# A change to a kernel

A Trainium2 kernel in raw Bass. Each change is traced through the code before it is run; then its result is given, and at the end why.

## The inputs

From the reference program:

~~~python
kernel_name = 'mk_adj_ffn_d1_adj_r2_1cf44f'
~~~

The reference program's inputs, by name, type and shape:

~~~text
x: float32 [32, 256, 128]
adj: float32 [256, 256]
L0_gnn_W_lin: float32 [128, 128]
L0_gnn_W_val: float32 [128, 128]
L0_gnn_a: float32 [4, 32]
L0_gnn_W_out: float32 [128, 128]
L0_gnn_src: int32 [256]
L0_gnn_dst: int32 [256]
L0_ffn_Wr: float32 [128, 8]
L0_ffn_br: float32 [8]
L0_ffn_W1: float32 [8, 128, 256]
L0_ffn_b1: float32 [8, 256]
L0_ffn_W2: float32 [8, 256, 128]
L0_ffn_b2: float32 [8, 128]
L0_ffn_gamma: float32 [128]
L0_ffn_beta: float32 [128]
~~~

## The kernel

This version passes the check below. Parts that the changes do not touch are left out, as marked.

~~~python
import concourse.bass as bass
from concourse import mybir
from contextlib import ExitStack
def gnn_moe_program(nc, x, adj, nets, a_col, router, experts, edges_row, edges_col, br, b2, gamma, beta, out):
    f32 = mybir.dt.float32
    f32r = mybir.dt.float32r
    i32 = mybir.dt.int32
    u32 = mybir.dt.uint32
    ALU = mybir.AluOpType
    ACT = mybir.ActivationFunctionType
    AX = mybir.AxisListType
    P = 128
    B, N, D = x.shape
    C = N // P
    E = edges_row.shape[1]
    K = E // P
    H = 4
    DH = D // H
    X = br.shape[0]
    F = (experts.shape[1] // X) // 2 // P * P
    FC = F // P
    EW = F + FC + FC * D
    TOP = 2
    ROWS = B * H
    G = 2
    NP = B // G
    T = G * C
    CAPACITY = float(-(-B * N * 5 // 4 // X))
    SLOPE = 0.2
    LN_EPS = 1e-5
    LOG_EPS = 1e-8
    LOW = -1e30
    ctx = ExitStack()
    with ctx:
        def sb(name, shape, dt=f32):
            return ctx.enter_context(nc.sbuf_tensor(name, shape, dt))
        def sem(name):
            return ctx.enter_context(nc.semaphore(name))
        x_sb = sb("x_sb", [P, B * N // P * D])
        v_sb = sb("v_sb", [P, B * K * D])
        uT_sb = v_sb
        nets_sb = sb("nets_sb", [P, 3 * D])
        experts_sb = sb("experts_sb", [P, X * EW])
        gamma_sb = sb("gamma_sb", [P, D])
        beta_sb = sb("beta_sb", [P, D])
        router_sb = sb("router_sb", [P, X])
        br_sb = sb("br_sb", [B, X])
        b2_sb = sb("b2_sb", [X, D])
        adj_sb = sb("adj_sb", [P, C * N])
        a_sb = sb("a_sb", [P, 1])
        a_heads = sb("a_heads", [P, H])
        ident = sb("ident", [P, P])
        ones = sb("ones", [P, P])
# ... lines 54 to 65 left out
        before = sb("before", [P, K * E])
        rank = sb("rank", [P, K])
        place = sb("place", [P, K * E])
        placed = sb("placed", [P, K * 2 * E])
# ... lines 70 to 72 left out
        target_of = sb("target_of", [P, C * E])
        gather = sb("gather", [P, C * 2 * E], f32r)
        spread = sb("spread", [P, K * N])
        target_hot = sb("target_hot", [P, K * N])
        adj_pick = sb("adj_pick", [P, K * N])
        log_adj = sb("log_adj", [P, K])
        same = sb("same", [P, E + 1])
        start_low = sb("start_low", [P, E])
        is_last = sb("is_last", [P, E])
        stats = sb("stats", [P, 2 * T * 6])
        mean_var = sb("mean_var", [P, 2 * T * 2])
        var_eps = sb("var_eps", [P, 2 * T])
        rstd = sb("rstd", [P, 2 * T])
        shift = sb("shift", [P, 2 * C])
        z = sb("z", [P, 2 * T * D])
        z_hi = sb("z_hi", [P, 2 * T * D], f32r)
        z_lo = sb("z_lo", [P, 2 * T * D], f32r)
        gathered = sb("gathered", [P, 2 * G * 2 * E])
        q_low = sb("q_low", [P, 2 * G * E])
        act_q = sb("act_q", [P, 2 * G * E])
        av = sb("av", [P, 2 * G * K * D])
        yT = sb("yT", [P, 2 * G * N])
# ... lines 95 to 102 left out
        seg_sum = sb("seg_sum", [ROWS, E])
        attn = sb("attn", [ROWS, E])
        attn_e = sb("attn_e", [P, K * ROWS])
        route = sb("route", [B, 24 * X])
        top_i = sb("top_i", [B, 8], u32)
        small = sb("small", [B, 16])
        spread_w = sb("spread_w", [B, B * 2 * TOP])
        dense_wT = sb("dense_wT", [X, B])
        weight_bc = sb("weight_bc", [P, B * 2 * TOP])
        offsets_i = sb("offsets_i", [P, B * TOP], i32)
        b2_mix = sb("b2_mix", [P, B])
        w1_sel = sb("w1_sel", [P, 2 * G * TOP * (F + FC)])
        w2_sel = sb("w2_sel", [P, 2 * G * TOP * FC * D])
        hT = sb("hT", [P, 2 * G * TOP * FC * N])
        sT = sb("sT", [P, 2 * G * N])
        y = z
        y_gamma = q_low
        y_beta = act_q
        psum = ctx.enter_context(nc.psum_tensor("psum", [P, 8 * 512], f32))
        banks = [psum[:, n * 512:(n + 1) * 512] for n in range(8)]
        XCH = 8
        s_edges, s_nets, s_adj, s_route_in, s_experts = (sem(n) for n in (
            "s_edges", "s_nets", "s_adj", "s_route_in", "s_experts"))
        s_x = [sem(f"s_x_in{n}") for n in range(XCH)]
        s_const, s_ident, s_prep, s_prep_pe, s_prep_act = (sem(n) for n in (
            "s_const", "s_ident", "s_prep", "s_prep_pe", "s_prep_act"))
        s_stats, s_mv, s_ve, s_rstd, s_z, s_zhi, s_zlo, s_G, s_gt, s_vp, s_vs, s_lr, s_e = (
            sem(n) for n in ("s_stats", "s_mv", "s_ve", "s_rstd", "s_z", "s_zhi", "s_zlo", "s_G", "s_gt",
                             "s_vp", "s_vs", "s_lr", "s_e"))
        s_sm, s_sm_pe, s_sm_act = sem("s_sm"), sem("s_sm_pe"), sem("s_sm_act")
        s_av, s_y, s_ys, s_o, s_x1, s_shift, s_u_dve, s_u_act, s_t, s_ut = (
            sem(n) for n in ("s_av", "s_y", "s_ys", "s_o", "s_x1", "s_shift", "s_u_dve", "s_u_act", "s_t", "s_ut"))
        s_rt, s_rt_pe, s_rt_act = sem("s_rt"), sem("s_rt_pe"), sem("s_rt_act")
        s_w1, s_w2, s_h, s_gelu, s_f, s_s, s_tr, s_yn, s_yg, s_yb, s_res, s_out = (
            sem(n) for n in ("s_w1", "s_w2", "s_h", "s_gelu", "s_f", "s_s", "s_tr", "s_yn", "s_yg", "s_yb",
                             "s_res", "s_out"))
        block = ctx.enter_context(nc.Block())
        def live(n):
            return not isinstance(n, int) or 0 <= n < NP
        def turns(eng, lag, turn):
            head = max(lag + lag % 2, 2)
            for i in range(head):
                turn(i, i % 2)
            with eng.Fori(head // 2, NP // 2) as j:
                turn(2 * j, 0)
                turn(2 * j + 1, 1)
            for i in range(NP, NP + lag):
                turn(i, i % 2)
        def cut(t, b, width, at=0, n=None):
            return t[:, bass.ds(b * width + at, width if n is None else n)]
        W_LIN, W_VAL, W_OUT = (nets_sb[:, n * D:(n + 1) * D] for n in range(3))
        def layer_norm_scale(pool, n, s, done):
            var = cut(mean_var, s, 2 * T).rearrange("p (t k) -> p t k", k=2)[:, :, 1]
            nc.gpsimd.tensor_tensor(cut(var_eps, s, T), var, ln_eps[:, :], ALU.add).then_inc(s_ve, 1)
            pool.wait_ge(s_ve, done + n + 1)
            nc.gpsimd.tensor_tensor(cut(rstd, s, T), cut(var_eps, s, T), minus_half[:, :],
                                    ALU.pow).then_inc(s_rstd, 1)
        def statistics(src, s):
            for t in range(T):
                last = nc.vector.bn_stats(cut(stats, s, T * 6, t * 6, 6), src[:, t * D:(t + 1) * D])
            last.then_inc(s_stats, 1)
        def means(s):
            for t in range(T):
                last = nc.vector.bn_aggr(cut(mean_var, s, T * 2, t * 2, 2), cut(stats, s, T * 6, t * 6, 6))
            last.then_inc(s_mv, 1)
        def normed(dst, src, s, slots, done):
            for t in slots:
                last = nc.vector.tensor_scalar(dst[:, t * D:(t + 1) * D], src[:, t * D:(t + 1) * D],
# ... lines 171 to 174 left out
        def _(sp):
            step = B // XCH
            def load_x(n):
                sp.dma_start(x_sb[:, n * step * C * D:(n + 1) * step * C * D]
                             .rearrange("p (b k) -> p b k", b=step),
                             x[n * step:(n + 1) * step].rearrange("b (p c) d -> p b (c d)", p=P)
                             ).then_inc(s_x[n], 16)
            sp.dma_start(edges_row_i[:], edges_row[0].partition_broadcast(P)).then_inc(s_edges, 16)
            sp.dma_start(edges_col_i[:], edges_col).then_inc(s_edges, 16)
            load_x(0)
            sp.dma_start(nets_sb[:], nets).then_inc(s_nets, 16)
            sp.dma_start(a_sb[:], a_col).then_inc(s_nets, 16)
            sp.dma_start(adj_sb[:].rearrange("p (c m) -> p c m", c=C),
                         adj.rearrange("(p c) m -> p c m", p=P)).then_inc(s_adj, 16)
            for n in range(1, XCH):
                load_x(n)
            sp.dma_start(router_sb[:], router).then_inc(s_route_in, 16)
            sp.dma_start(br_sb[:], br.partition_broadcast(B)).then_inc(s_route_in, 16)
            sp.dma_start(b2_sb[:], b2).then_inc(s_route_in, 16)
            sp.dma_start(gamma_sb[:], gamma.partition_broadcast(P)).then_inc(s_route_in, 16)
            sp.dma_start(beta_sb[:], beta.partition_broadcast(P)).then_inc(s_route_in, 16)
            sp.dma_start(experts_sb[:], experts).then_inc(s_experts, 16)
            with sp.Fori(0, NP) as n:
                sp.wait_ge(s_res, n + 1)
                sp.dma_start(out[bass.ds(n * G, G)].rearrange("b (p c) d -> p b (c d)", p=P),
                             cut(x_sb, n, T * D).rearrange("p (b k) -> p b k", b=G)).then_inc(s_out, 16)
            sp.wait_ge(s_out, 16 * NP)
        @block.gpsimd
        def _(pool):
# ... lines 204 to 209 left out
            nc.gpsimd.iota(node_row[:].rearrange("p (c n) -> p c n", c=C), [[1, C], [C, P]], base=0,
                           channel_multiplier=0, allow_small_or_imprecise_dtypes=True).then_inc(s_const, 1)
            nc.gpsimd.memset(ones[:], 1.0).then_inc(s_const, 1)
            nc.gpsimd.memset(minus_half[:], -0.5).then_inc(s_const, 1)
            nc.gpsimd.memset(ln_eps[:], LN_EPS).then_inc(s_const, 1)
            nc.gpsimd.memset(ident[:], 0.0).then_inc(s_ident, 1)
            pool.wait_ge(s_ident, 1)
            nc.gpsimd.affine_select(out=ident[:], in_=ident[:], compare_op=ALU.not_equal, fill=1.0, base=0,
                                    pattern=[[-1, P]], channel_multiplier=1).then_inc(s_ident, 1)
            pool.wait_ge(s_const, 7)
            def turn(n, s):
                pool.wait_ge(s_mv, n + 1)
                layer_norm_scale(pool, n, s, 0)
            turns(pool, 0, turn)
            def turn(n, s):
                pool.wait_ge(s_mv, NP + n + 1)
                if not isinstance(n, int) or n >= 2:
                    pool.wait_ge(s_u_act, n - 1)
                layer_norm_scale(pool, n, s, NP)
            turns(pool, 0, turn)
            pool.wait_ge(s_route_in, 16 * 5)
            def turn(i, r):
                if live(i):
                    pool.wait_ge(s_mv, 2 * NP + i + 1)
                    layer_norm_scale(pool, i, r, 2 * NP)
                if live(i - 1):
                    n, s = i - 1, (r + 1) % 2
                    pair = [cut(t, s, T * D).rearrange("p (t d) -> p t d", t=T) for t in (y, y_gamma, y_beta)]
                    pool.wait_ge(s_yn, n + 1)
                    nc.gpsimd.tensor_tensor(pair[1], pair[0], gamma_sb[:].unsqueeze(1).to_broadcast([P, T, D]),
                                            ALU.mult).then_inc(s_yg, 1)
                    pool.wait_ge(s_yg, n + 1)
                    nc.gpsimd.tensor_tensor(pair[2], pair[1], beta_sb[:].unsqueeze(1).to_broadcast([P, T, D]),
                                            ALU.add).then_inc(s_yb, 1)
            turns(pool, 1, turn)
        @block.scalar
        def _(act):
            nc.scalar.preload_act_table_set("natural_log_exp_and_others")
            act.wait_ge(s_prep, PREP_ADJ)
            nc.scalar.activation(log_adj[:], rank[:], ACT.Ln).then_inc(s_prep_act, 1)
            def turn(i, r):
                if live(i - 2):
                    n, s = i - 2, r
                    act.wait_ge(s_z, n + 1)
                    nc.scalar.copy(cut(z_hi, s, T * D), cut(z, s, T * D)).then_inc(s_zhi, 1)
                if live(i - 3):
                    n, s = i - 3, (r + 1) % 2
                    act.wait_ge(s_G, n + 1)
                    nc.scalar.copy(cut(gathered, s, G * 2 * E), psum[:, 2 * s * 512:(2 * s + G) * 512]
                                   ).then_inc(s_gt, 1)
                if live(i - 4):
                    n, s = i - 4, r
                    act.wait_ge(s_vp, n + 1)
                    nc.scalar.mul(cut(q_low, s, G * E), banks[4 + s], SLOPE)
                    nc.scalar.copy(cut(v_sb, n, G * K * D), banks[6]).then_inc(s_vs, 1)
            turns(act, 4, turn)
            act.wait_ge(s_sm, SM_SHIFTED)
            nc.scalar.activation(expo[:], shifted[:], ACT.Exp).then_inc(s_sm_act, 1)
            def turn(i, r):
                if live(i - 2):
                    n, s = i - 2, r
                    act.wait_ge(s_y, n + 1)
                    nc.scalar.copy(cut(yT, s, G * N), banks[s]).then_inc(s_ys, 1)
                if live(i - 7):
                    n, s = i - 7, (r + 1) % 2
                    act.wait_ge(s_t, n + 1)
                    for g in range(G):
                        last = nc.scalar.activation(cut(uT_sb, n, G * N, g * N, N),
                                                    banks[4 + s][:, g * N:(g + 1) * N], ACT.Copy,
                                                    accum_out=cut(usum, n, G, g, 1))
                    last.then_inc(s_ut, 1)
                if live(i - 5):
                    n, s = i - 5, (r + 1) % 2
                    act.wait_ge(s_shift, n + 1)
                    if isinstance(i, int) and i >= NP:
                        act.wait_ge(s_t, n - 1)
                    for c in range(C):
                        t = C + c
                        last = nc.scalar.activation(cut(u, s * T + t, D), cut(x_sb, n, T * D, t * D, D),
                                                    ACT.Identity, bias=cut(shift, s, C, c, 1),
                                                    scale=cut(rstd, s, T, t, 1))
                    last.then_inc(s_u_act, 1)
            turns(act, 7, turn)
            act.wait_ge(s_rt, RT_SHIFT1)
            nc.scalar.activation(route[:, 3 * X:4 * X], route[:, 2 * X:3 * X], ACT.Exp).then_inc(s_rt_act, 1)
            act.wait_ge(s_rt, RT_SHIFT2)
            nc.scalar.activation(route[:, 9 * X:10 * X], route[:, 8 * X:9 * X], ACT.Exp).then_inc(s_rt_act, 1)
            act.wait_ge(s_rt, RT_DIFF)
            nc.scalar.activation(small[:, 8:9], small[:, 7:8], ACT.Exp).then_inc(s_rt_act, 1)
            nc.scalar.preload_act_table(ACT.Gelu)
            def choose_w1(n, s, g):
                for k in range(TOP):
                    off = nc.scalar.value_load(offsets_i[0:1, bass.ds((n * G + g) * TOP + k, 1)],
                                               min_val=0, max_val=(X - 1) * EW)
                    last = nc.scalar.copy(cut(w1_sel, (s * G + g) * TOP + k, F + FC),
                                          experts_sb[:, bass.ds(off, F + FC)])
                last.then_inc(s_w1, 1)
            act.wait_ge(s_experts, 16)
            act.wait_ge(s_rt, RT_OFFSETS)
            for g in range(G):
                choose_w1(0, 0, g)
            def turn(n, s):
                for g in range(G):
                    act.wait_ge(s_h, G * n + g + 1)
                    for k in range(TOP):
                        for c in range(FC):
                            m = (s * G + g) * TOP + k
                            last = nc.scalar.activation(
                                cut(hT, m * FC + c, N), banks[2 * g + k][:, c * N:(c + 1) * N], ACT.Gelu,
                                bias=cut(w1_sel, m, F + FC, F + c, 1))
                    last.then_inc(s_gelu, 1)
                    if live(n + 1) and not (isinstance(n, int) and n == NP - 1):
                        choose_w1(n + 1, (s + 1) % 2, g)
            for n in range(2):
                turn(n, n)
            with act.Fori(1, NP // 2 - 1) as j:
# ... lines 326 to 330 left out
        def _(dve):
            prep = [0]
            def chain(ins, s, n, hold=True):
                n[0] += 1
                ins.then_inc(s, 1)
                if hold:
                    dve.wait_ge(s, n[0])
            dve.wait_ge(s_edges, 32)
            dve.wait_ge(s_const, 7)
            chain(nc.vector.tensor_copy(edges_col_f[:], edges_col_i[:]), s_prep, prep)
# ... lines 341 to 401 left out
            def turn(i, r):
                if live(i - 1):
                    dve.wait_ge(s_stats, i)
                if live(i - 2):
                    n, s = i - 2, r
                    dve.wait_ge(s_rstd, n + 1)
                    normed(cut(z, s, T * D), cut(x_sb, n, T * D), s, range(T), s_z)
                if live(i - 1):
                    means((r + 1) % 2)
                if live(i):
                    statistics(cut(x_sb, i, T * D), r)
                if live(i - 2):
                    n, s = i - 2, r
                    dve.wait_ge(s_zhi, n + 1)
                    nc.vector.tensor_tensor(cut(z_lo, s, T * D), cut(z, s, T * D),
                                            cut(z_hi, s, T * D).bitcast(f32), ALU.subtract).then_inc(s_zlo, 1)
                if live(i - 4):
                    n, s = i - 4, r
                    dve.wait_ge(s_vs, n + 1)
                    nc.vector.tensor_tensor(cut(act_q, s, G * E), banks[4 + s], cut(q_low, s, G * E),
                                            ALU.max).then_inc(s_lr, 1)
# ... lines 423 to 489 left out
            def col(n):
                return route[:, n * X:(n + 1) * X]
            def softmax(at, out_at, src, n_act):
# ... lines 493 to 498 left out
                chain(nc.vector.tensor_scalar(col(out_at + 2), col(out_at + 1), small[:, at + 2:at + 3], None,
                                              ALU.mult), s_rt, rt)
            dve.wait_ge(s_route_in, 16 * 5)
            dve.wait_ge(s_rt_pe, 1)
            chain(nc.vector.scalar_tensor_tensor(out=col(1), in0=banks[6][0:B, 0:X], scalar=1.0 / N,
                                                 in1=br_sb[:], op0=ALU.mult, op1=ALU.add), s_rt, rt)
            softmax(0, 2, col(1), 1)
            assert rt[0] == RT_PROBS
            dve.wait_ge(s_rt_pe, 2)
            chain(nc.vector.tensor_scalar(col(5), banks[7][0:B, 0:X], float(N), None, ALU.mult), s_rt, rt)
            chain(nc.vector.reciprocal(col(6), col(5)), s_rt, rt)
# ... lines 510 to 519 left out
            chain(nc.vector.tensor_scalar(small[:, 9:10], small[:, 8:9], 1.0, None, ALU.add), s_rt, rt)
            chain(nc.vector.reciprocal(small[:, 10:11], small[:, 9:10]), s_rt, rt)
            chain(nc.vector.tensor_tensor(small[:, 11:12], small[:, 10:11], small[:, 8:9], ALU.mult), s_rt, rt)
            chain(nc.vector.tensor_scalar(small[:, 12:12 + TOP], route[:, 12 * X:12 * X + TOP], float(EW), None,
                                          ALU.mult), s_rt, rt)
            chain(nc.vector.tensor_tensor(
                spread_w[:].rearrange("p (b q) -> p b q", q=2 * TOP),
                ident[0:B, 0:B].unsqueeze(2).to_broadcast([B, B, 2 * TOP]),
                small[:, 10:10 + 2 * TOP].unsqueeze(1).to_broadcast([B, B, 2 * TOP]), ALU.mult),
                s_rt, rt, False)
            for k in range(TOP):
                chain(nc.vector.tensor_scalar(col(13 + k), count_row[0:B, 0:X],
                                              route[:, 12 * X + k:12 * X + k + 1], small[:, 10 + k:11 + k],
                                              ALU.is_equal, ALU.mult), s_rt, rt, k == TOP - 1)
            chain(nc.vector.tensor_tensor(col(15), col(13), col(14), ALU.add), s_rt, rt, False)
            assert rt[0] == RT_DENSE
            dve.wait_ge(s_rt_pe, 4)
            chain(nc.vector.tensor_copy(dense_wT[:], banks[6][0:X, 0:B]), s_rt, rt, False)
            chain(nc.vector.tensor_copy(weight_bc[:], banks[7][:, 0:B * 2 * TOP]), s_rt, rt)
            assert rt[0] == RT_TURNED
            chain(nc.vector.tensor_copy(
                offsets_i[:].rearrange("p (b k) -> p b k", k=TOP),
                weight_bc[:].rearrange("p (b q) -> p b q", q=2 * TOP)[:, :, TOP:2 * TOP]), s_rt, rt)
            assert rt[0] == RT_OFFSETS
            dve.wait_ge(s_rt_pe, 5)
            chain(nc.vector.tensor_copy(b2_mix[:], banks[6][:, 0:B]), s_rt, rt)
            dve.wait_ge(s_experts, 16)
            def turn(i, r):
                if live(i - 3):
                    dve.wait_ge(s_tr, i - 3 + 1)
                if live(i - 2):
                    n, s = i - 2, r
                    dve.wait_ge(s_f, n + 1)
                    for g in range(G):
                        last = nc.vector.scalar_tensor_tensor(
                            out=cut(sT, s * G + g, N), in0=banks[4 + s][:, g * N:(g + 1) * N],
                            scalar=cut(b2_mix, n, G, g, 1), in1=cut(uT_sb, n, G * N, g * N, N),
                            op0=ALU.add, op1=ALU.add)
                    last.then_inc(s_s, 1)
                if live(i - 3):
                    statistics(banks[6 + (r + 1) % 2], (r + 1) % 2)
                    dve.wait_ge(s_stats, 2 * NP + i - 3 + 1)
                if live(i - 5):
                    n, s = i - 5, (r + 1) % 2
                    pair = cut(x_sb, n, T * D)
                    dve.wait_ge(s_yb, n + 1)
                    nc.vector.tensor_tensor(pair, cut(y_beta, s, T * D), pair, ALU.add).then_inc(s_res, 1)
                if live(i - 3):
                    means((r + 1) % 2)
                if live(i):
                    for m in range(G * TOP):
                        off = nc.vector.value_load(offsets_i[0:1, bass.ds(i * G * TOP + m, 1)],
                                                   min_val=0, max_val=(X - 1) * EW)
                        g, k = m // TOP, m % TOP
                        last = nc.vector.tensor_scalar(
                            cut(w2_sel, r * G * TOP + m, FC * D), experts_sb[:, bass.ds(off + F + FC, FC * D)],
                            cut(weight_bc, i, G * 2 * TOP, g * 2 * TOP + k, 1), None, ALU.mult)
                    last.then_inc(s_w2, 1)
                if live(i - 3):
                    n, s = i - 3, (r + 1) % 2
                    dve.wait_ge(s_rstd, 2 * NP + n + 1)
                    normed(cut(y, s, T * D), banks[6 + s], s, range(T), s_yn)
            turns(dve, 5, turn)
        @block.tensor
        def _(pe):
            def mm(out_, lhsT, rhs, start=True, stop=True):
                return nc.tensor.matmul(out_, lhsT, rhs, start=start, stop=stop)
            pe.wait_ge(s_prep, PREP_PLACED)
# ... lines 588 to 596 left out
            pe.wait_ge(s_prep, PREP_GATHER)
            pe.wait_ge(s_adj, 16)
            for k in range(K):
                for c in range(C):
# ... lines 601 to 604 left out
            def turn(i, r):
                if live(i - 2):
                    n, s = i - 2, r
                    pe.wait_ge(s_zlo, n + 1)
                    for g in range(G):
                        for c in range(C):
                            for part in (z_hi, z_lo):
                                last = mm(banks[2 * s + g], cut(part, s * T + g * C + c, D),
                                          cut(gather, c, 2 * E),
                                          c == 0 and part is z_hi, c == C - 1 and part is z_lo)
                    last.then_inc(s_G, 1)
                if live(i - 3):
                    n, s = i - 3, (r + 1) % 2
                    pe.wait_ge(s_gt, n + 1)
                    for g in range(G):
                        mm(banks[4 + s][:, g * E:(g + 1) * E], W_LIN, cut(gathered, s * G + g, 2 * E, 0, E))
                    if not isinstance(n, int) or n >= 1:
                        pe.wait_ge(s_vs, n)
                    for g in range(G):
                        for k in range(K):
                            last = mm(banks[6][:, (g * K + k) * D:(g * K + k + 1) * D],
                                      cut(gathered, s * G + g, 2 * E, E + k * P, P), W_VAL)
                    last.then_inc(s_vp, 1)
                if live(i - 4):
                    n, s = i - 4, r
                    pe.wait_ge(s_lr, n + 1)
                    for m in range(G * K):
                        last = mm(cut(banks[7], n, G * K * H, m * H, H), cut(act_q, s * G * K + m, P), a_heads[:])
                    last.then_inc(s_e, 1)
# ... lines 634 to 644 left out
            def turn(i, r):
                if live(i - 6):
                    n, s = i - 6, r
                    pe.wait_ge(s_u_dve, n + 1)
                    pe.wait_ge(s_u_act, n + 1)
                    for t in range(T):
                        last = nc.tensor.transpose(banks[4 + s][:, t * P:(t + 1) * P],
                                                   cut(u, s * T + t, D), ident[:])
                    last.then_inc(s_t, 1)
                if live(i - 1):
                    n, s = i - 1, (r + 1) % 2
                    pe.wait_ge(s_av, n + 1)
                    for g in range(G):
                        for k in range(K):
                            last = mm(banks[s][:, g * N:(g + 1) * N], cut(av, (s * G + g) * K + k, D),
                                      cut(spread, k, N), k == 0, k == K - 1)
                    last.then_inc(s_y, 1)
                if live(i - 2):
                    n, s = i - 2, r
                    pe.wait_ge(s_ys, n + 1)
                    if isinstance(n, int) and n == NP - 1:
                        pe.wait_ge(s_x1, n - 1)
                    for t in range(T):
                        last = mm(banks[2 + s][:, t * D:(t + 1) * D], cut(yT, s * T + t, P), W_OUT)
                    last.then_inc(s_o, 1)
            turns(pe, 6, turn)
            pe.wait_ge(s_route_in, 16 * 5)
            pe.wait_ge(s_ut, NP)
            mm(banks[6][0:B, 0:X], usum[:], router_sb[:]).then_inc(s_rt_pe, 1)
            pe.wait_ge(s_rt, RT_PROBS)
            mm(banks[7][0:B, 0:X], ones[0:B, 0:B], route[:, 4 * X:5 * X]).then_inc(s_rt_pe, 1)
            pe.wait_ge(s_rt, RT_DENSE)
            nc.tensor.transpose(banks[6][0:X, 0:B], route[:, 15 * X:16 * X], ident[0:B, 0:B]).then_inc(s_rt_pe, 1)
            mm(banks[7][:, 0:B * 2 * TOP], ones[0:B, :], spread_w[:]).then_inc(s_rt_pe, 1)
            pe.wait_ge(s_rt, RT_TURNED)
            mm(banks[6][:, 0:B], b2_sb[:], dense_wT[:]).then_inc(s_rt_pe, 1)
            pe.wait_ge(s_rt, RT_OFFSETS + 1)
            def turn(i, r):
                for g in range(G):
                    if live(i):
                        n, s = i, r
                        pe.wait_ge(s_w1, G * n + g + 1)
                        if not isinstance(n, int) or n >= 1:
                            pe.wait_ge(s_gelu, G * (n - 1) + g + 1)
                        for k in range(TOP):
                            for c in range(FC):
                                last = mm(banks[2 * g + k][:, c * N:(c + 1) * N],
                                          cut(w1_sel, (s * G + g) * TOP + k, F + FC, c * P, P),
                                          cut(uT_sb, n, G * N, g * N, N))
                        last.then_inc(s_h, 1)
                    if live(i - 2) and g == 0:
                        n, s = i - 2, r
                        pe.wait_ge(s_s, n + 1)
                        for t in range(T):
                            last = nc.tensor.transpose(banks[6 + s][:, t * P:(t + 1) * P],
                                                       cut(sT, s * T + t, P), ident[:])
                        last.then_inc(s_tr, 1)
                    if live(i - 1):
                        n, s = i - 1, (r + 1) % 2
                        if g == 0:
                            pe.wait_ge(s_w2, n + 1)
                        pe.wait_ge(s_gelu, G * n + g + 1)
                        for k in range(TOP):
                            for c in range(FC):
                                m = (s * G + g) * TOP + k
                                last = mm(banks[4 + s][:, g * N:(g + 1) * N], cut(w2_sel, m * FC + c, D),
                                          cut(hT, m * FC + c, N), k == 0 and c == 0,
                                          k == TOP - 1 and c == FC - 1)
                        if g == G - 1:
                            last.then_inc(s_f, 1)
            turns(pe, 2, turn)
PREP_PLACED = 12
PREP_GATHER = 22
PREP_ADJ = 34
SM_LOGITS = 2
SM_SHIFTED = 7
SM_ATTN = 12
RT_SHIFT1 = 3
RT_PROBS = 6
RT_SHIFT2 = 12
RT_DIFF = 18
RT_DENSE = 27
RT_TURNED = 29
RT_OFFSETS = 30
def kernel(**inputs):
    import numpy as np
    import concourse.bacc as bacc
    from concourse import mybir
    from concourse.bass_utils import run_bass_kernel_spmd
    get = {k: np.asarray(v) for k, v in inputs.items()}
    P = 128
    W1, b1, W2 = get["L0_ffn_W1"], get["L0_ffn_b1"], get["L0_ffn_W2"]
    X, D, F = W1.shape
    src, dst = get["L0_gnn_src"], get["L0_gnn_dst"]
    K = src.shape[0] // P
    arrays = {
        "x": get["x"],
        "adj": get["adj"],
        "nets": np.concatenate([get["L0_gnn_W_lin"].T, get["L0_gnn_W_val"].T, get["L0_gnn_W_out"].T], axis=1),
        "a_col": get["L0_gnn_a"].reshape(D, 1),
        "router": get["L0_ffn_Wr"],
        "experts": np.concatenate([W1.transpose(1, 0, 2), b1.reshape(X, F // P, P).transpose(2, 0, 1),
                                   W2.reshape(X, F // P, P, D).transpose(2, 0, 1, 3).reshape(P, X, -1)],
                                  axis=2).reshape(P, -1),
        "edges_row": src.reshape(1, -1),
        "edges_col": np.concatenate([src.reshape(K, P).T, dst.reshape(K, P).T], axis=1),
        "br": get["L0_ffn_br"],
        "b2": get["L0_ffn_b2"],
        "gamma": get["L0_ffn_gamma"],
        "beta": get["L0_ffn_beta"],
    }
    nc = bacc.Bacc("TRN2", target_bir_lowering=False, num_devices=1)
    given, args = {}, []
    for name, a in arrays.items():
        a = np.ascontiguousarray(a)
        given[f"in_{name}"] = a
        args.append(nc.dram_tensor(f"in_{name}", a.shape, mybir.dt.from_np(a.dtype), kind="ExternalInput").ap())
    args.append(nc.dram_tensor("out_y", get["x"].shape, mybir.dt.float32, kind="ExternalOutput").ap())
# ... lines 763 to 766 left out
~~~

## The check

Each version is built for the chip and then run in the instruction-level simulator with its race detector on. The run must end, and the outputs must be finite and agree with the reference within bounds. A version can fail by a data race, a semaphore race, a deadlock, NaN or inf, wrong values, a read of memory that it has not written, or a refusal by the build. The simulator fills memory that was never written with NaN and refuses most reads of bytes that still belong to an earlier tile.

## Change 1, to the kernel above

~~~diff
--- before.py
+++ after.py
@@ -1,7 +1,7 @@
 import concourse.bass as bass
 from concourse import mybir
 from contextlib import ExitStack
-def gnn_moe_program(nc, x, adj, nets, a_col, router, experts, edges_row, edges_col, br, b2, gamma, beta, out):
+def gnn_moe_program(nc, x, adj, nets, a_col, router, w1, w2, edges_row, edges_col, br, biases, gamma, beta, out):
     f32 = mybir.dt.float32
     f32r = mybir.dt.float32r
     i32 = mybir.dt.int32
@@ -9,6 +9,7 @@
     ALU = mybir.AluOpType
     ACT = mybir.ActivationFunctionType
     AX = mybir.AxisListType
+    ACTIVATION, VECTOR = mybir.EngineType.Activation, mybir.EngineType.DVE
     P = 128
     B, N, D = x.shape
     C = N // P
@@ -17,9 +18,10 @@
     H = 4
     DH = D // H
     X = br.shape[0]
-    F = (experts.shape[1] // X) // 2 // P * P
+    F = w1.shape[1] // X
     FC = F // P
-    EW = F + FC + FC * D
+    EW = F
+    assert EW == FC * D
     TOP = 2
     ROWS = B * H
     G = 2
@@ -40,12 +42,13 @@
         v_sb = sb("v_sb", [P, B * K * D])
         uT_sb = v_sb
         nets_sb = sb("nets_sb", [P, 3 * D])
-        experts_sb = sb("experts_sb", [P, X * EW])
+        w1_parts = sb("w1_parts", [P, 2 * X * EW], f32r)
+        w2_sb = sb("w2_sb", [P, X * EW])
         gamma_sb = sb("gamma_sb", [P, D])
         beta_sb = sb("beta_sb", [P, D])
         router_sb = sb("router_sb", [P, X])
         br_sb = sb("br_sb", [B, X])
-        b2_sb = sb("b2_sb", [X, D])
+        biases_sb = sb("biases_sb", [X, F + D])
         adj_sb = sb("adj_sb", [P, C * N])
         a_sb = sb("a_sb", [P, 1])
         a_heads = sb("a_heads", [P, H])
@@ -73,8 +76,7 @@
         target_of = sb("target_of", [P, C * E])
         gather = sb("gather", [P, C * 2 * E], f32r)
         spread = sb("spread", [P, K * N])
-        target_hot = sb("target_hot", [P, K * N])
-        adj_pick = sb("adj_pick", [P, K * N])
+        target_hot, adj_pick = placed[:, 0:K * N], before
         log_adj = sb("log_adj", [P, K])
         same = sb("same", [P, E + 1])
         start_low = sb("start_low", [P, E])
@@ -103,26 +105,27 @@
         seg_sum = sb("seg_sum", [ROWS, E])
         attn = sb("attn", [ROWS, E])
         attn_e = sb("attn_e", [P, K * ROWS])
-        route = sb("route", [B, 24 * X])
+        route = sb("route", [B, 18 * X])
         top_i = sb("top_i", [B, 8], u32)
         small = sb("small", [B, 16])
         spread_w = sb("spread_w", [B, B * 2 * TOP])
-        dense_wT = sb("dense_wT", [X, B])
+        expertT = sb("expertT", [X, (TOP + 1) * B])
         weight_bc = sb("weight_bc", [P, B * 2 * TOP])
         offsets_i = sb("offsets_i", [P, B * TOP], i32)
+        b1_sel = sb("b1_sel", [P, FC * TOP * B])
         b2_mix = sb("b2_mix", [P, B])
-        w1_sel = sb("w1_sel", [P, 2 * G * TOP * (F + FC)])
-        w2_sel = sb("w2_sel", [P, 2 * G * TOP * FC * D])
+        w1_sel = sb("w1_sel", [P, 2 * G * TOP * 2 * EW], f32r)
+        w2_sel = gathered
         hT = sb("hT", [P, 2 * G * TOP * FC * N])
-        sT = sb("sT", [P, 2 * G * N])
-        y = z
-        y_gamma = q_low
-        y_beta = act_q
+        sT = yT
+        w1_sb = hT
+        uT_hi, uT_lo = z_hi, z_lo
+        centred = q_low
         psum = ctx.enter_context(nc.psum_tensor("psum", [P, 8 * 512], f32))
         banks = [psum[:, n * 512:(n + 1) * 512] for n in range(8)]
         XCH = 8
-        s_edges, s_nets, s_adj, s_route_in, s_experts = (sem(n) for n in (
-            "s_edges", "s_nets", "s_adj", "s_route_in", "s_experts"))
+        s_edges, s_nets, s_adj, s_route_in, s_w1_in, s_w2_in = (sem(n) for n in (
+            "s_edges", "s_nets", "s_adj", "s_route_in", "s_w1_in", "s_w2_in"))
         s_x = [sem(f"s_x_in{n}") for n in range(XCH)]
         s_const, s_ident, s_prep, s_prep_pe, s_prep_act = (sem(n) for n in (
             "s_const", "s_ident", "s_prep", "s_prep_pe", "s_prep_act"))
@@ -133,9 +136,9 @@
         s_av, s_y, s_ys, s_o, s_x1, s_shift, s_u_dve, s_u_act, s_t, s_ut = (
             sem(n) for n in ("s_av", "s_y", "s_ys", "s_o", "s_x1", "s_shift", "s_u_dve", "s_u_act", "s_t", "s_ut"))
         s_rt, s_rt_pe, s_rt_act = sem("s_rt"), sem("s_rt_pe"), sem("s_rt_act")
-        s_w1, s_w2, s_h, s_gelu, s_f, s_s, s_tr, s_yn, s_yg, s_yb, s_res, s_out = (
-            sem(n) for n in ("s_w1", "s_w2", "s_h", "s_gelu", "s_f", "s_s", "s_tr", "s_yn", "s_yg", "s_yb",
-                             "s_res", "s_out"))
+        s_w1_hi, s_w1_lo, s_uhi, s_ulo, s_xb = (sem(n) for n in ("s_w1_hi", "s_w1_lo", "s_uhi", "s_ulo", "s_xb"))
+        s_w1, s_w2, s_h, s_gelu, s_f, s_s, s_tr, s_c, s_res, s_out = (
+            sem(n) for n in ("s_w1", "s_w2", "s_h", "s_gelu", "s_f", "s_s", "s_tr", "s_c", "s_res", "s_out"))
         block = ctx.enter_context(nc.Block())
         def live(n):
             return not isinstance(n, int) or 0 <= n < NP
@@ -150,6 +153,11 @@
                 turn(i, i % 2)
         def cut(t, b, width, at=0, n=None):
             return t[:, bass.ds(b * width + at, width if n is None else n)]
+        def load_offsets(engine, n):
+            _, values = nc.values_load_multi_w_load_instructions(
+                offsets_i[0:1, bass.ds(n * G * TOP, G * TOP)], engines=[engine], min_val=0, max_val=(X - 1) * EW,
+                skip_runtime_bounds_check_because="the offsets are clamped to the table where they are computed")
+            return values
         W_LIN, W_VAL, W_OUT = (nets_sb[:, n * D:(n + 1) * D] for n in range(3))
         def layer_norm_scale(pool, n, s, done):
             var = cut(mean_var, s, 2 * T).rearrange("p (t k) -> p t k", k=2)[:, :, 1]
@@ -190,10 +198,11 @@
                 load_x(n)
             sp.dma_start(router_sb[:], router).then_inc(s_route_in, 16)
             sp.dma_start(br_sb[:], br.partition_broadcast(B)).then_inc(s_route_in, 16)
-            sp.dma_start(b2_sb[:], b2).then_inc(s_route_in, 16)
+            sp.dma_start(biases_sb[:], biases).then_inc(s_route_in, 16)
             sp.dma_start(gamma_sb[:], gamma.partition_broadcast(P)).then_inc(s_route_in, 16)
             sp.dma_start(beta_sb[:], beta.partition_broadcast(P)).then_inc(s_route_in, 16)
-            sp.dma_start(experts_sb[:], experts).then_inc(s_experts, 16)
+            sp.dma_start(w1_sb[:, 0:X * EW], w1).then_inc(s_w1_in, 16)
+            sp.dma_start(w2_sb[:], w2).then_inc(s_w2_in, 16)
             with sp.Fori(0, NP) as n:
                 sp.wait_ge(s_res, n + 1)
                 sp.dma_start(out[bass.ds(n * G, G)].rearrange("b (p c) d -> p b (c d)", p=P),
@@ -221,6 +230,9 @@
                 pool.wait_ge(s_mv, n + 1)
                 layer_norm_scale(pool, n, s, 0)
             turns(pool, 0, turn)
+            pool.wait_ge(s_w1_hi, 1)
+            nc.gpsimd.tensor_tensor(w1_parts[:, X * EW:2 * X * EW], w1_sb[:, 0:X * EW],
+                                    w1_parts[:, 0:X * EW].bitcast(f32), ALU.subtract).then_inc(s_w1_lo, 1)
             def turn(n, s):
                 pool.wait_ge(s_mv, NP + n + 1)
                 if not isinstance(n, int) or n >= 2:
@@ -230,18 +242,17 @@
             pool.wait_ge(s_route_in, 16 * 5)
             def turn(i, r):
                 if live(i):
-                    pool.wait_ge(s_mv, 2 * NP + i + 1)
-                    layer_norm_scale(pool, i, r, 2 * NP)
-                if live(i - 1):
-                    n, s = i - 1, (r + 1) % 2
-                    pair = [cut(t, s, T * D).rearrange("p (t d) -> p t d", t=T) for t in (y, y_gamma, y_beta)]
-                    pool.wait_ge(s_yn, n + 1)
-                    nc.gpsimd.tensor_tensor(pair[1], pair[0], gamma_sb[:].unsqueeze(1).to_broadcast([P, T, D]),
-                                            ALU.mult).then_inc(s_yg, 1)
-                    pool.wait_ge(s_yg, n + 1)
-                    nc.gpsimd.tensor_tensor(pair[2], pair[1], beta_sb[:].unsqueeze(1).to_broadcast([P, T, D]),
-                                            ALU.add).then_inc(s_yb, 1)
-            turns(pool, 1, turn)
+                    pool.wait_ge(s_uhi, i + 1)
+                    nc.gpsimd.tensor_tensor(cut(uT_lo, r, G * N), cut(uT_sb, i, G * N),
+                                            cut(uT_hi, r, G * N).bitcast(f32), ALU.subtract).then_inc(s_ulo, 1)
+                if live(i - 4):
+                    pool.wait_ge(s_mv, 2 * NP + i - 4 + 1)
+                    layer_norm_scale(pool, i - 4, r, 2 * NP)
+                if live(i):
+                    pair = cut(x_sb, i, T * D).rearrange("p (t d) -> p t d", t=T)
+                    nc.gpsimd.tensor_tensor(pair, pair, beta_sb[:].unsqueeze(1).to_broadcast([P, T, D]),
+                                            ALU.add).then_inc(s_xb, 1)
+            turns(pool, 4, turn)
         @block.scalar
         def _(act):
             nc.scalar.preload_act_table_set("natural_log_exp_and_others")
@@ -263,6 +274,8 @@
                     nc.scalar.mul(cut(q_low, s, G * E), banks[4 + s], SLOPE)
                     nc.scalar.copy(cut(v_sb, n, G * K * D), banks[6]).then_inc(s_vs, 1)
             turns(act, 4, turn)
+            act.wait_ge(s_w1_in, 16)
+            nc.scalar.copy(w1_parts[:, 0:X * EW], w1_sb[:, 0:X * EW]).then_inc(s_w1_hi, 1)
             act.wait_ge(s_sm, SM_SHIFTED)
             nc.scalar.activation(expo[:], shifted[:], ACT.Exp).then_inc(s_sm_act, 1)
             def turn(i, r):
@@ -297,29 +310,37 @@
             act.wait_ge(s_rt, RT_DIFF)
             nc.scalar.activation(small[:, 8:9], small[:, 7:8], ACT.Exp).then_inc(s_rt_act, 1)
             nc.scalar.preload_act_table(ACT.Gelu)
-            def choose_w1(n, s, g):
+            def split_u(n, s):
+                nc.scalar.copy(cut(uT_hi, s, G * N), cut(uT_sb, n, G * N)).then_inc(s_uhi, 1)
+            def choose_w1(s, g, offsets):
                 for k in range(TOP):
-                    off = nc.scalar.value_load(offsets_i[0:1, bass.ds((n * G + g) * TOP + k, 1)],
-                                               min_val=0, max_val=(X - 1) * EW)
-                    last = nc.scalar.copy(cut(w1_sel, (s * G + g) * TOP + k, F + FC),
-                                          experts_sb[:, bass.ds(off, F + FC)])
+                    chosen = w1_parts[:].rearrange("p (h e) -> p h e", h=2)[:, :, bass.ds(offsets[g * TOP + k], EW)]
+                    last = nc.scalar.copy(cut(w1_sel, (s * G + g) * TOP + k, 2 * EW)
+                                          .rearrange("p (h e) -> p h e", h=2), chosen)
                 last.then_inc(s_w1, 1)
-            act.wait_ge(s_experts, 16)
+            split_u(0, 0)
+            act.wait_ge(s_w1_lo, 1)
             act.wait_ge(s_rt, RT_OFFSETS)
+            offsets = load_offsets(ACTIVATION, 0)
             for g in range(G):
-                choose_w1(0, 0, g)
+                choose_w1(0, g, offsets)
+            act.wait_ge(s_rt, RT_B1)
             def turn(n, s):
+                more = live(n + 1) and not (isinstance(n, int) and n == NP - 1)
+                offsets = load_offsets(ACTIVATION, n + 1) if more else None
                 for g in range(G):
                     act.wait_ge(s_h, G * n + g + 1)
                     for k in range(TOP):
                         for c in range(FC):
-                            m = (s * G + g) * TOP + k
                             last = nc.scalar.activation(
-                                cut(hT, m * FC + c, N), banks[2 * g + k][:, c * N:(c + 1) * N], ACT.Gelu,
-                                bias=cut(w1_sel, m, F + FC, F + c, 1))
+                                cut(hT, ((s * G + g) * TOP + k) * FC + c, N),
+                                banks[2 * g + k][:, c * N:(c + 1) * N], ACT.Gelu,
+                                bias=b1_sel[:, bass.ds(n * G + g + (c * TOP + k) * B, 1)])
                     last.then_inc(s_gelu, 1)
-                    if live(n + 1) and not (isinstance(n, int) and n == NP - 1):
-                        choose_w1(n + 1, (s + 1) % 2, g)
+                    if more:
+                        if g == 0:
+                            split_u(n + 1, (s + 1) % 2)
+                        choose_w1((s + 1) % 2, g, offsets)
             for n in range(2):
                 turn(n, n)
             with act.Fori(1, NP // 2 - 1) as j:
@@ -520,8 +541,8 @@
             chain(nc.vector.tensor_scalar(small[:, 9:10], small[:, 8:9], 1.0, None, ALU.add), s_rt, rt)
             chain(nc.vector.reciprocal(small[:, 10:11], small[:, 9:10]), s_rt, rt)
             chain(nc.vector.tensor_tensor(small[:, 11:12], small[:, 10:11], small[:, 8:9], ALU.mult), s_rt, rt)
-            chain(nc.vector.tensor_scalar(small[:, 12:12 + TOP], route[:, 12 * X:12 * X + TOP], float(EW), None,
-                                          ALU.mult), s_rt, rt)
+            chain(nc.vector.tensor_scalar(small[:, 12:12 + TOP], route[:, 12 * X:12 * X + TOP], float(EW),
+                                          float((X - 1) * EW), ALU.mult, ALU.min), s_rt, rt)
             chain(nc.vector.tensor_tensor(
                 spread_w[:].rearrange("p (b q) -> p b q", q=2 * TOP),
                 ident[0:B, 0:B].unsqueeze(2).to_broadcast([B, B, 2 * TOP]),
@@ -529,21 +550,26 @@
                 s_rt, rt, False)
             for k in range(TOP):
                 chain(nc.vector.tensor_scalar(col(13 + k), count_row[0:B, 0:X],
-                                              route[:, 12 * X + k:12 * X + k + 1], small[:, 10 + k:11 + k],
-                                              ALU.is_equal, ALU.mult), s_rt, rt, k == TOP - 1)
-            chain(nc.vector.tensor_tensor(col(15), col(13), col(14), ALU.add), s_rt, rt, False)
+                                              route[:, 12 * X + k:12 * X + k + 1], None,
+                                              ALU.is_equal), s_rt, rt, k == TOP - 1)
+            chain(nc.vector.tensor_scalar(col(16), col(13), small[:, 10:11], None, ALU.mult), s_rt, rt)
+            chain(nc.vector.scalar_tensor_tensor(out=col(15), in0=col(14), scalar=small[:, 11:12], in1=col(16),
+                                                 op0=ALU.mult, op1=ALU.add), s_rt, rt, False)
             assert rt[0] == RT_DENSE
-            dve.wait_ge(s_rt_pe, 4)
-            chain(nc.vector.tensor_copy(dense_wT[:], banks[6][0:X, 0:B]), s_rt, rt, False)
+            dve.wait_ge(s_rt_pe, 3)
             chain(nc.vector.tensor_copy(weight_bc[:], banks[7][:, 0:B * 2 * TOP]), s_rt, rt)
-            assert rt[0] == RT_TURNED
             chain(nc.vector.tensor_copy(
                 offsets_i[:].rearrange("p (b k) -> p b k", k=TOP),
-                weight_bc[:].rearrange("p (b q) -> p b q", q=2 * TOP)[:, :, TOP:2 * TOP]), s_rt, rt)
+                weight_bc[:].rearrange("p (b q) -> p b q", q=2 * TOP)[:, :, TOP:2 * TOP]), s_rt, rt, False)
             assert rt[0] == RT_OFFSETS
+            dve.wait_ge(s_rt_pe, 4)
+            chain(nc.vector.tensor_copy(expertT[:], banks[6][0:X, 0:(TOP + 1) * B]), s_rt, rt)
+            assert rt[0] == RT_TURNED
             dve.wait_ge(s_rt_pe, 5)
-            chain(nc.vector.tensor_copy(b2_mix[:], banks[6][:, 0:B]), s_rt, rt)
-            dve.wait_ge(s_experts, 16)
+            chain(nc.vector.tensor_copy(b1_sel[:], banks[7][:, 0:FC * TOP * B]), s_rt, rt, False)
+            assert rt[0] == RT_B1
+            chain(nc.vector.tensor_copy(b2_mix[:], banks[7][:, FC * TOP * B:(FC * TOP + 1) * B]), s_rt, rt)
+            dve.wait_ge(s_w2_in, 16)
             def turn(i, r):
                 if live(i - 3):
                     dve.wait_ge(s_tr, i - 3 + 1)
@@ -559,27 +585,38 @@
                 if live(i - 3):
                     statistics(banks[6 + (r + 1) % 2], (r + 1) % 2)
                     dve.wait_ge(s_stats, 2 * NP + i - 3 + 1)
-                if live(i - 5):
-                    n, s = i - 5, (r + 1) % 2
-                    pair = cut(x_sb, n, T * D)
-                    dve.wait_ge(s_yb, n + 1)
-                    nc.vector.tensor_tensor(pair, cut(y_beta, s, T * D), pair, ALU.add).then_inc(s_res, 1)
+                if live(i - 4):
+                    n, s = i - 4, r
+                    dve.wait_ge(s_rstd, 2 * NP + n + 1)
+                    dve.wait_ge(s_xb, n + 1)
+                    if isinstance(n, int) and n == NP - 1:
+                        dve.wait_ge(s_c, NP)
+                    for t in range(T):
+                        tile = cut(x_sb, n, T * D, t * D, D)
+                        last = nc.vector.scalar_tensor_tensor(
+                            out=tile, in0=cut(centred, s * T + t, D), scalar=cut(rstd, s, T, t, 1), in1=tile,
+                            op0=ALU.mult, op1=ALU.add)
+                    last.then_inc(s_res, 1)
                 if live(i - 3):
                     means((r + 1) % 2)
                 if live(i):
+                    offsets = load_offsets(VECTOR, i)
                     for m in range(G * TOP):
-                        off = nc.vector.value_load(offsets_i[0:1, bass.ds(i * G * TOP + m, 1)],
-                                                   min_val=0, max_val=(X - 1) * EW)
                         g, k = m // TOP, m % TOP
                         last = nc.vector.tensor_scalar(
-                            cut(w2_sel, r * G * TOP + m, FC * D), experts_sb[:, bass.ds(off + F + FC, FC * D)],
+                            cut(w2_sel, r * G * TOP + m, FC * D), w2_sb[:, bass.ds(offsets[m], EW)],
                             cut(weight_bc, i, G * 2 * TOP, g * 2 * TOP + k, 1), None, ALU.mult)
                     last.then_inc(s_w2, 1)
                 if live(i - 3):
                     n, s = i - 3, (r + 1) % 2
-                    dve.wait_ge(s_rstd, 2 * NP + n + 1)
-                    normed(cut(y, s, T * D), banks[6 + s], s, range(T), s_yn)
-            turns(dve, 5, turn)
+                    dve.wait_ge(s_mv, 2 * NP + n + 1)
+                    for t in range(T):
+                        last = nc.vector.scalar_tensor_tensor(
+                            out=cut(centred, s * T + t, D), in0=banks[6 + s][:, t * D:(t + 1) * D],
+                            scalar=cut(mean_var, s, 2 * T, 2 * t, 1), in1=gamma_sb[:],
+                            op0=ALU.subtract, op1=ALU.mult)
+                    last.then_inc(s_c, 1)
+            turns(dve, 4, turn)
         @block.tensor
         def _(pe):
             def mm(out_, lhsT, rhs, start=True, stop=True):
@@ -673,24 +710,35 @@
             mm(banks[6][0:B, 0:X], usum[:], router_sb[:]).then_inc(s_rt_pe, 1)
             pe.wait_ge(s_rt, RT_PROBS)
             mm(banks[7][0:B, 0:X], ones[0:B, 0:B], route[:, 4 * X:5 * X]).then_inc(s_rt_pe, 1)
+            pe.wait_ge(s_rt, RT_SPREAD)
+            mm(banks[7][:, 0:B * 2 * TOP], ones[0:B, :], spread_w[:]).then_inc(s_rt_pe, 1)
             pe.wait_ge(s_rt, RT_DENSE)
-            nc.tensor.transpose(banks[6][0:X, 0:B], route[:, 15 * X:16 * X], ident[0:B, 0:B]).then_inc(s_rt_pe, 1)
-            mm(banks[7][:, 0:B * 2 * TOP], ones[0:B, :], spread_w[:]).then_inc(s_rt_pe, 1)
+            for m in range(TOP + 1):
+                last = nc.tensor.transpose(banks[6][0:X, m * B:(m + 1) * B], route[:, (13 + m) * X:(14 + m) * X],
+                                           ident[0:B, 0:B])
+            last.then_inc(s_rt_pe, 1)
             pe.wait_ge(s_rt, RT_TURNED)
-            mm(banks[6][:, 0:B], b2_sb[:], dense_wT[:]).then_inc(s_rt_pe, 1)
-            pe.wait_ge(s_rt, RT_OFFSETS + 1)
+            for c in range(FC):
+                mm(banks[7][:, c * TOP * B:(c + 1) * TOP * B], biases_sb[:, c * P:(c + 1) * P], expertT[:, 0:TOP * B])
+            mm(banks[7][:, FC * TOP * B:(FC * TOP + 1) * B], biases_sb[:, F:F + D],
+               expertT[:, TOP * B:(TOP + 1) * B]).then_inc(s_rt_pe, 1)
             def turn(i, r):
                 for g in range(G):
                     if live(i):
                         n, s = i, r
                         pe.wait_ge(s_w1, G * n + g + 1)
+                        if g == 0:
+                            pe.wait_ge(s_ulo, n + 1)
                         if not isinstance(n, int) or n >= 1:
                             pe.wait_ge(s_gelu, G * (n - 1) + g + 1)
                         for k in range(TOP):
                             for c in range(FC):
-                                last = mm(banks[2 * g + k][:, c * N:(c + 1) * N],
-                                          cut(w1_sel, (s * G + g) * TOP + k, F + FC, c * P, P),
-                                          cut(uT_sb, n, G * N, g * N, N))
+                                m = (s * G + g) * TOP + k
+                                for half, part in ((0, uT_hi), (0, uT_lo), (1, uT_hi)):
+                                    last = mm(banks[2 * g + k][:, c * N:(c + 1) * N],
+                                              cut(w1_sel, 2 * m + half, EW, c * P, P),
+                                              cut(part, s * G + g, N),
+                                              (half, part) == (0, uT_hi), half == 1)
                         last.then_inc(s_h, 1)
                     if live(i - 2) and g == 0:
                         n, s = i - 2, r
@@ -723,9 +771,11 @@
 RT_PROBS = 6
 RT_SHIFT2 = 12
 RT_DIFF = 18
-RT_DENSE = 27
-RT_TURNED = 29
+RT_SPREAD = 24
+RT_DENSE = 28
 RT_OFFSETS = 30
+RT_TURNED = 31
+RT_B1 = 32
 def kernel(**inputs):
     import numpy as np
     import concourse.bacc as bacc
@@ -743,13 +793,12 @@
         "nets": np.concatenate([get["L0_gnn_W_lin"].T, get["L0_gnn_W_val"].T, get["L0_gnn_W_out"].T], axis=1),
         "a_col": get["L0_gnn_a"].reshape(D, 1),
         "router": get["L0_ffn_Wr"],
-        "experts": np.concatenate([W1.transpose(1, 0, 2), b1.reshape(X, F // P, P).transpose(2, 0, 1),
-                                   W2.reshape(X, F // P, P, D).transpose(2, 0, 1, 3).reshape(P, X, -1)],
-                                  axis=2).reshape(P, -1),
+        "w1": W1.transpose(1, 0, 2).reshape(D, -1),
+        "w2": W2.reshape(X, F // P, P, D).transpose(2, 0, 1, 3).reshape(P, -1),
         "edges_row": src.reshape(1, -1),
         "edges_col": np.concatenate([src.reshape(K, P).T, dst.reshape(K, P).T], axis=1),
         "br": get["L0_ffn_br"],
-        "b2": get["L0_ffn_b2"],
+        "biases": np.concatenate([b1, get["L0_ffn_b2"]], axis=1),
         "gamma": get["L0_ffn_gamma"],
         "beta": get["L0_ffn_beta"],
     }
~~~

### Trace

1. Hunks in order. Signature and sizes: `experts` becomes `w1`, `w2`, and `b2` becomes `biases`; `EW = F`, with an assert. SBUF: `w1_parts`, `w2_sb`, `biases_sb`, `expertT` and `b1_sel` are new. `target_hot`, `adj_pick`, `w2_sel`, `sT`, `w1_sb`, `uT_hi/lo` and `centred` become aliases, and `route` shrinks to 18X. Semaphores: s_w1_in, s_w2_in, s_w1_hi, s_w1_lo, s_uhi, s_ulo, s_xb and s_c arrive; s_experts, s_yn, s_yg and s_yb go. `load_offsets` is new. SP: two weight loads. Pool: W1 low part, u low part, LN scale at lag 4, beta added into x_sb. ACT: high parts, two-part choice, bias from `b1_sel`. DVE: routing tail, centred/residual split, lag 4. PE: routing matmuls reordered, three-term first layer. Constants and host arrays follow.

2. Sizes. `FC * D == F = FC * P` makes D=128. Whole-bank copies give G*N=512 and 2E=512, so N=256, E=256, C=K=2, T=4. Two c chunks of N fill a bank, so FC=2 and EW=256. Taking B=32 and X=8: NP=16. Aliases: `w2_sel` needs 8*256=2048 and `gathered` has 2*2*512=2048. `sT` needs 1024 and `yT` has 1024. `uT_hi` slots are 512 wide, as are `z_hi` slots. `centred` uses T*D=512 per slot, equal to G*E. `w1_sb` needs 2048 of hT's 4096. `target_hot` needs 512 of placed's 1024; `adj_pick` needs 512 and `before` has it. All fit.

3. Space. Growth in words: experts +2032, w1_sel +2032, biases +256, expertT +64, b1_sel +128; savings 1024, 2048, 1024, 48. The net is +368 words, about 1.5 KB. Several allocations are left out, so no total can be formed.

4. Do `target_hot` and `adj_pick` clobber live prep data? `placed` feeds PE and `before` feeds the rank. The DVE prep lines and PE lines 588 to 596 are left out. The constants put placed at 12, gather at 22 and adj at 34, which agrees with the adjacency pick coming last, but the order stays unseen.

5. W1 split. DMA fills hT and increments s_w1_in to 16. ACT waits, writes the high half and increments s_w1_hi. Pool waits 1, subtracts into the low half and increments s_w1_lo. ACT waits 1 before `choose_w1`. Could a Gelu overwrite hT while Pool reads it? Gelu follows the same `act.wait_ge(s_w1_lo, 1)`, so no. The operands are SBUF only, so Pool is legal.

6. s_rt counts. The old RT_DENSE=27 follows RT_DIFF=18 with eight printed chains, so one more chain lies in the omitted lines. Then 9:10 is 20, reciprocal 21, product 22, offsets 23, spread 24 = RT_SPREAD. The masks are 25 and 26, col 16 is 27, col 15 is 28 = RT_DENSE. weight_bc is 29, offsets_i 30, expertT 31, b1_sel 32, b2_mix 33. All constants match.

7. Same-engine reads in that tail: the mask wait at 26 covers both masks, and col(16) is held before col(15). DVE's own offset load follows the hold at 33. ACT waits 30 before its load and 32 before the bias. Columns reach 16, below 18.

8. s_rt_pe: router 1, sum 2, spread 3, three transposes 4, biases 5. Bank 7 is read by DVE for weight_bc after 3 while PE writes only bank 6. PE rewrites bank 7 after s_rt 31, later than 29. Bank 6 is read after 4. The removed `RT_OFFSETS + 1` wait protected bank 6 from the loop; b2_mix is now read from bank 7, whose first user in the loop is a transpose behind `s_s`, and DVE issues that producer after its held b2_mix copy. Closed.

9. Bias layout. Output column is c*TOP*B + k*B + b; ACT reads n*G+g+(c*TOP+k)*B. Same. Columns reach 128+32=160, inside bank 7. The last 32 columns use the weighted mask, giving b2_mix.

10. First-layer matmul. For each (k,c) the order is hi·hi start, hi·lo, lo·hi stop. The Trainium skill's PSUM page says a start clears the bits of the whole bank but not its data. Chunk c=0 has finished before c=1 starts, so nothing is lost. Both operands are f32r; the readers that subtract use bitcast f32. `(half, part) == (0, uT_hi)` is true only for the first term, as the two tensors are distinct.

11. Slot reuse of uT_hi/lo. In ACT turn n, g=0, `split_u(n+1)` overwrites the slot of n-1. ACT has waited for s_h ≥ 2n+1; PE issued every h matmul of n-1 earlier, and the tensor engine page says matmuls complete in program order. Pool read hi(n-1) before s_ulo(n-1), which PE waited for. Closed. w1_sel(n+1,g) follows the same wait. For n=0 the slots hold old z parts, finished long before s_rt.

12. Is there a deadlock through Pool? Take turn 5. Pool needs s_uhi 6, from ACT turn 4 after h(4,0), from PE turn 4. That needs ulo(4) and gelu(3,0), both earlier. Pool then needs mv for 1, made in DVE turn 4. DVE turn 5 needs tr(2), f(3) and rstd(1); tr(2) and f(3) come from PE turn 4, whose s_s(2) is DVE turn 4. Every edge goes backward. On the tail, turns 16 to 19, Pool runs only the scale for 12 to 15 and DVE finishes 15 in turn 19.

13. LN reuse. means(n+2) in DVE turn n+5 overwrites the variance Pool reads for n; the residual in that turn first waits rstd(n+1), so Pool is past n. Pool rewrites rstd slot s only after mv(n+2), issued after residual(n) in turn n+4. The centred read in turn n+4 is separated by the wait on that turn's statistics. For n=15 no statistics remain, and `dve.wait_ge(s_c, NP)` covers it. The mean is guarded by the s_mv wait.

14. x_sb. Pool adds beta to pair i after s_uhi i+1. ACT issued that copy after s_rt waits that follow PE's `s_ut, NP`, so all u reads and LN reads of x_sb are over. DVE waits s_xb n+1, SP waits s_res. Arithmetic: (y-mean)*gamma*rstd + (x+beta), the same result.

15. Other aliases. DVE writes w2_sel(n) after s_f(n-2). sT(n) follows the wait for tr(n-1), hence tr(n-2). hT(n) follows s_h(n), later than f(n-2) on PE. Bank 6+s is read for centred in turn n+3, before the s_s(n+2) that lets PE rewrite it.

16. Offsets: `load_offsets` reads four values within 64, and the min clamps them to (X-1)*EW, so the slice stays inside. The ACT loop's left-out tail turns make n=NP-1 load nothing.

17. Weighing. No printed line shows a fault. The riskiest new access is hT doubling as the W1 landing buffer, closed by `act.wait_ge(s_w1_lo, 1)`. The remaining doubts are the unseen order of `placed` and `before`, and total space. The forecast is a pass.

Verdict before the run: it passes the check (chance of passing: 84 in 100).

### Result

The version passed the check.

## Why change 1 passed

A near version failed with a data race:

~~~text
RaceCondition: Single-core race (core 0)
READ(q_low) without proper synchronization with prior op WRITE(q_low) which is DVE instruction #861, but this READ is only synchronized with DVE instructions through #860.
Prior Instruction I-2050 : DVE TensorScalarPtr wait:S[s_mv]>=48 out=[dt.float32@q_low_set+512:[[1024, 128], [1, 128]]] in=[dt.float32@psum_set+3584:[[4096, 128], [1, 128]], dt.float32@mean_var_set+8:[[16, 128], [1, 1]], dt.float32@gamma_sb_set:[[128, 128], [1, 128]]] op0=AluOpType.subtract reverse0=False op1=AluOpType.mult reverse1=False apply_transpose=False is_tensor_scalar_addr=False is_scalar_tensor_tensor=True is_tensor_tensor_scan=False negate_second_output=False 
[cut]
~~~

From that version to this one:

~~~diff
--- before.py
+++ after.py
@@ -590,4 +590,6 @@
                     dve.wait_ge(s_rstd, 2 * NP + n + 1)
                     dve.wait_ge(s_xb, n + 1)
+                    if isinstance(n, int) and n == NP - 1:
+                        dve.wait_ge(s_c, NP)
                     for t in range(T):
                         tile = cut(x_sb, n, T * D, t * D, D)
~~~

The weakest point is the last residual. DVE writes `centred` (`q_low`) for pair n in turn n+3 and reads it back in turn n+4. Up to n=14, turn n+4 first waits on `s_stats` for statistics issued after that write. For n=15 the read falls in turn 19, where `live(i - 3)` asks about 16 and is false, so no statistics run. `dve.wait_ge(s_rstd, ...)` and `dve.wait_ge(s_xb, ...)` do not help: rstd comes from `means(...)`, issued before the centred write, and `s_xb` from Pool's beta add.

The near version lacked only the guarded `dve.wait_ge(s_c, NP)`. Its message names #861, a subtract/mult write to `q_low_set+512` with `wait:S[s_mv]>=48`. With NP=16 that is 2*16+16, so n=15, slot 1, t=0, bank 7. The read was covered only through #860, likely the final `bn_aggr`. The message does not print the reader; it is likely the t=0 residual.

`last.then_inc(s_c, 1)` reaches 16 after the four writes for n=15, so the added wait orders the read. The rule comes from the message. The Trainium skill's VectorE page agrees that the drain does not make a same-engine read-after-write safe. What the near version would do on a chip: not run.

The trace in hindsight. The forecast was right. Step 13 decided it: it saw that "For n=15 no statistics remain" and named `dve.wait_ge(s_c, NP)`, exactly the line the near version lacks. Step 17 nevertheless ranked the hT landing buffer as the riskiest access; no run shown tests that wait. The message confirms NP=16 (48 = 2*16+16), T=4 (`mean_var` row of 16) and a `q_low` row of 1024. X=8 in steps 2 and 3 follows from the printed shape of `L0_ffn_br`. Step 4 rested on left-out prep lines, step 6 on one left-out chain, and step 16 on left-out tail turns. The pass settles, for the simulator, the doubts about space and about the `placed` and `before` aliases.

To carry over. When a software-pipelined loop passes a value between turns on one DVE queue, check which wait covers the last trip: a wait supplied by a younger stage disappears in the drain turns where that stage is no longer live, and the read, if nothing else covers it, then needs a completion wait or an explicit drain.
